# A change to a kernel

A Trainium2 kernel in Tile. Each change is traced through the code before it is run; then its result is given, and at the end why.

## The inputs

From the reference program:

~~~python
kernel_name = 'mk_adj_seq_d2_adj_256_48dfc1'
~~~

The reference program's inputs, by name, type and shape:

~~~text
x: float32 [64, 256, 256]
adj: int32 [64, 256, 256]
L0_gnn_W1: float32 [256, 256]
L0_gnn_a1: float32 [512, 1]
L0_gnn_W2: float32 [256, 256]
L0_gnn_a2: float32 [512, 1]
L0_gnn_w_ff1: float32 [256, 1024]
L0_gnn_b_ff1: float32 [1024]
L0_gnn_w_ff2: float32 [1024, 256]
L0_gnn_b_ff2: float32 [256]
L0_gnn_g_ln1: float32 [256]
L0_gnn_b_ln1: float32 [256]
L0_gnn_g_ln2: float32 [256]
L0_gnn_b_ln2: float32 [256]
L1_gnn_Wq: float32 [256, 256]
L1_gnn_bq: float32 [256]
L1_gnn_Wk: float32 [256, 256]
L1_gnn_bk: float32 [256]
L1_gnn_Wv: float32 [4, 256, 256]
L1_gnn_bv: float32 [4, 256]
L1_gnn_Wo: float32 [256, 256]
L1_gnn_bo: float32 [256]
L1_gnn_W1: float32 [256, 1024]
L1_gnn_b1: float32 [1024]
L1_gnn_W2: float32 [1024, 256]
L1_gnn_b2: float32 [256]
L1_gnn_g1: float32 [256]
L1_gnn_beta1: float32 [256]
L1_gnn_g2: float32 [256]
L1_gnn_beta2: float32 [256]
~~~

## The kernel

This version passes the check below. Parts that the changes do not touch are left out, as marked.

~~~python
import math
from contextlib import ExitStack
import concourse.bass as bass
import concourse.tile as tile
from concourse import mybir
from concourse.masks import make_identity
from concourse._compat import with_exitstack
F32 = mybir.dt.float32
I32 = mybir.dt.int32
AF = mybir.ActivationFunctionType
ALU = mybir.AluOpType
AX = mybir.AxisListType
PSUM = bass.MemoryType.PSUM
P = 128
NEG = -9000000000000000.0
ALPHA = 0.2
# ... lines 17 to 26 left out
):
    nc = tc.nc
    B, N, F = x.shape
    FF = g_wf1.shape[1]
    NR = t_Wv.shape[0]
    H = 8
    DH = F // H
    KB = F // P
    FB = FF // P
    NB = N // P
    G = 2
    T = G * NB
    TN = G * N
    HPB = P // DH
    assert F == 256 and N == 256 and TN == 512 and DH == 32
    const = ctx.enter_context(tc.tile_pool(name="gconst", bufs=1))
    io = ctx.enter_context(tc.tile_pool(name="gio", bufs=2))
    work = ctx.enter_context(tc.tile_pool(name="gwork", bufs=2))
    psum = ctx.enter_context(tc.tile_pool(name="gpsum", bufs=1, space=PSUM))
    ctx.enter_context(nc.allow_non_contiguous_dma(reason="vectors, once"))
    def bank(name):
        return psum.tile([P, 512], F32, tag="g", name=name, bufs=3)
# ... lines 49 to 80 left out
        wt = work.tile([P, KB, F], F32, tag="h1", name=f"{name}wt", bufs=1)
# ... lines 82 to 98 left out
    wf1, wf2 = weight(g_wf1, "wf1"), weight(g_wf2, "wf2")
    bf1 = column(g_bf1, "bf1")
    lg1, lb1 = column(g_g1, "lg1"), column(g_b1, "lb1")
    lg2, lb2 = column(g_g2, "lg2"), column(g_b2, "lb2")
    rg1, rb1, rg2, rb2 = row(g_g1, "rg1"), row(g_b1, "rb1"), row(g_g2, "rg2"), row(g_b2, "rb2")
    rbf2, rbo, rbt2 = row(g_bf2, "rbf2"), row(t_bo, "rbo"), row(t_b2, "rbt2")
    wq, wk, wo = weight(t_Wq, "wq"), weight(t_Wk, "wk"), weight(t_Wo, "wo")
    bq, bk = column(t_bq, "bq"), column(t_bk, "bk")
# ... lines 107 to 111 left out
    b1 = column(t_b1, "b1")
    lg3, lb3 = column(t_g1, "lg3"), column(t_be1, "lb3")
    rg3, rb3, rg4, rb4 = row(t_g1, "rg3"), row(t_be1, "rb3"), row(t_g2, "rg4"), row(t_be2, "rb4")
# ... lines 115 to 117 left out
    def to_features(src, name, scale=None, shift=None):
        dst = work.tile([P, KB, TN], F32, tag="hT", name=name, bufs=3)
        for k in range(KB):
            ps = bank(f"{name}p{k}")
            for t in range(T):
                nc.tensor.transpose(ps[:, t * P:(t + 1) * P], src[:, t, k * P:(k + 1) * P], ident)
            if scale is None:
                nc.vector.tensor_copy(dst[:, k, :], ps)
            else:
                nc.vector.tensor_scalar(dst[:, k, :], ps, scale[:, k:k + 1], shift[:, k:k + 1],
                                        op0=ALU.mult, op1=ALU.add)
        return dst
    def adjacency(u, af):
        aT, off = [], []
# ... lines 132 to 137 left out
            a = work.tile([P, NB * N], F32, tag="aT", name=f"aT{u}_{b}", bufs=4)
# ... lines 139 to 144 left out
    def gat_weighted(u, l, hT, weights, off):
        we, wa = weights
        name = f"{u}_{l}"
        rows = bank(f"rows{name}")
        for k in range(KB):
            nc.tensor.matmul(rows, wa[:, k, :], hT[:, k, :], start=(k == 0), stop=(k == KB - 1))
        wh = work.tile([P, T, F + 1], F32, tag="wh", name=f"wh{name}")
# ... lines 152 to 164 left out
        rz = work.tile([P, T], F32, tag="rz", name=f"rz{name}")
        for b in range(G):
# ... lines 167 to 171 left out
            for t in range(b * NB, (b + 1) * NB):
                nc.scalar.activation(s[:, t, :], s[:, t, :], AF.Exp, bias=nm[:, t:t + 1],
                                     accum_out=z[:, t:t + 1])
# ... lines 175 to 179 left out
    def add_blocks(u, name, y, res, b, lhs, rhs, n):
        ps = bank(f"{name}{u}_{b}")
        for i in range(NB):
            t = b * NB + i
            for k in range(n):
                nc.tensor.matmul(ps[:, i * F:(i + 1) * F], lhs(t, k), rhs(b, k),
                                 start=(k == 0), stop=(k == n - 1))
        bt = slice(b * NB, (b + 1) * NB)
        nc.vector.tensor_tensor(y[:, bt, :].rearrange("p t f -> p (t f)"), ps,
                                res[:, bt, :].rearrange("p t f -> p (t f)"), ALU.add)
    def normed(u, l, y):
        st = work.tile([P, T, 6], F32, tag="st", name=f"st{u}_{l}")
        mv = work.tile([P, T, 2], F32, tag="mv", name=f"mv{u}_{l}")
        ve = work.tile([P, T], F32, tag="ve", name=f"ve{u}_{l}")
        rs = work.tile([P, T], F32, tag="rs", name=f"rs{u}_{l}")
        for t in range(T):
            nc.vector.bn_stats(st[:, t, :], y[:, t, :])
            nc.vector.bn_aggr(mv[:, t, :], st[:, t, :])
        nc.vector.tensor_scalar(ve, mv[:, :, 1], EPS, None, op0=ALU.add)
        nc.gpsimd.tensor_tensor(rs, ve, mhalf, ALU.pow)
        for t in range(T):
            nc.vector.tensor_scalar(y[:, t, :], y[:, t, :], mv[:, t, 0:1], rs[:, t:t + 1],
                                    op0=ALU.subtract, op1=ALU.mult)
        return y
    def affine(u, l, xn, g, b):
        r = work.tile([P, T, F], F32, tag="res", name=f"res{u}_{l}")
        nc.gpsimd.tensor_mul(r, xn, g[:, None, :].to_broadcast([P, T, F]))
        nc.gpsimd.tensor_add(r, r, b[:, None, :].to_broadcast([P, T, F]))
        return r
    def feed_forward(u, l, hT, wi, bi, func, wo_, res):
        h1 = work.tile([P, FB, TN], F32, tag="h1", name=f"h1{u}_{l}", bufs=1)
# ... lines 211 to 221 left out
    def attention(u, hT, aT):
        qk = []
# ... lines 224 to 232 left out
        q, k_ = qk
# ... lines 234 to 245 left out
        def weighted(b, h):
            m, a = divmod(h, HPB)
            hp = slice(a * DH, (a + 1) * DH)
# ... lines 249 to 258 left out
            for i in range(NB):
                nc.scalar.activation(e[:, i, :], ps[:, i, :], AF.Exp, bias=nm[:, 0, i:i + 1],
                                     scale=isd, accum_out=nm[:, 1, i:i + 1])
# ... lines 262 to 264 left out
        def applied(b, h, e, po):
            m, a = divmod(h, HPB)
            hp = slice(a * DH, (a + 1) * DH)
# ... lines 268 to 295 left out
    with tc.For_i(0, B // G, 1) as at:
        u = "g"
        xs, af = load(at)
        aT, off = adjacency(u, af)
        hT = to_features(xs, f"xT{u}")
        att, whs = gat_weighted(u, 0, hT, gat1, off)
        hT = work.tile([P, KB, TN], F32, tag="hT", name=f"gT{u}", bufs=3)
# ... lines 303 to 318 left out
        hT = to_features(xn, f"h1T{u}", lg1, lb1)
# ... lines 320 to 322 left out
        hT = to_features(xn, f"h2T{u}", lg2, lb2)
# ... lines 324 to 330 left out
        hT = to_features(xn, f"h3T{u}", lg3, lb3)
# ... lines 332 to 344 left out
):
    nc = tc.nc
    B, N, F = x.shape
    FF = g_wf1.shape[1]
    H = 8
    DH = F // H
    KB = F // P
    FB = FF // P
    NB = N // P
    G = 2
    T = G * NB
    TN = G * N
    NG = B // G
    HPB = P // DH
    WX = F + 4
    WH = F + 2
    assert F == 256 and N == 256 and TN == 512 and DH == 32
    const = ctx.enter_context(tc.tile_pool(name="const", bufs=1))
    io = ctx.enter_context(tc.tile_pool(name="io", bufs=2))
    work = ctx.enter_context(tc.tile_pool(name="work", bufs=2))
    psum = ctx.enter_context(tc.tile_pool(name="psum", bufs=1, space=PSUM))
    ctx.enter_context(nc.allow_non_contiguous_dma(reason="vectors, once"))
    def bank(name):
        return psum.tile([P, 512], F32, tag="g", name=name, bufs=6)
    Q = P // 32
    def load_x(u):
        xq = io.tile([P, KB, TN], F32, tag="xq", name=f"xq{u}", bufs=1)
        xu = x[G * u:G * (u + 1)].rearrange("b (n r) (k q c) -> q k r (b n) c", r=32, k=KB, c=32)
        for q in range(Q):
            for k in range(KB):
                nc.sync.dma_start(xq[q * 32:(q + 1) * 32, k, :].rearrange("r (n c) -> r n c", c=32), xu[q, k])
        g[u].update(xq=xq)
    def load_rows(u):
        y = io.tile([P, T, F], F32, tag="y", name=f"y{u}", bufs=4)
        nc.sync.dma_start(y, x[G * u:G * (u + 1)].rearrange("b (c p) f -> p (b c) f", p=P))
        g[u].update(y=y)
    def load_adjacency(u):
        aq = io.tile([P, T, N], I32, tag="aq", name=f"aq{u}", bufs=1)
        au = adj[G * u:G * (u + 1)].rearrange("b (n r) (j q c) -> q b r j n c", r=32, j=NB, c=32)
        for q in range(Q):
            for b in range(G):
                nc.sync.dma_start(
                    aq[q * 32:(q + 1) * 32, b * NB:(b + 1) * NB, :].rearrange("r j (n c) -> r j n c", c=32),
                    au[q, b])
        g[u].update(aq=aq)
    def load_first():
        h1 = work.tile([P, FB, TN], F32, tag="h1", name="first", bufs=1)
# ... lines 392 to 405 left out
    lowg = const.tile([P, T], F32, name="lowg")
# ... lines 407 to 414 left out
    def columns(vs, name, queue, tag):
        ns = [v.shape[0] // P for v in vs]
        rows = work.tile([P, KB, TN], F32, tag=tag, name=f"{name}r", bufs=1)[:, 0, 0:P]
        t = const.tile([P, sum(ns)], F32, name=name)
        at, views = 0, []
# ... lines 420 to 423 left out
        ps = bank(f"{name}p")
# ... lines 425 to 433 left out
    def gat_weights():
        w1s = work.tile([P, KB, F], F32, tag="hT", name="gw1")
        nc.scalar.dma_start(w1s, g_W1.rearrange("(c p) f -> p c f", p=P))
        w2e = work.tile([P, KB, WX], F32, tag="wh", name="gw2e")
# ... lines 438 to 466 left out
    wf1, wf2 = weight(g_wf1, "wf1"), weight(g_wf2, "wf2")
    lg1, lb1, bf1, lg2, lb2, bq, bk, lg3, lb3, b1 = columns(
        (g_g1, g_b1, g_bf1, g_g2, g_b2, t_bq, t_bk, t_g1, t_be1, t_b1), "cols", nc.scalar, "q")
    rg1, rb1, rg2, rb2 = row(g_g1, "rg1"), row(g_b1, "rb1"), row(g_g2, "rg2"), row(g_b2, "rb2")
    wq, wk, wo = weight(t_Wq, "wq"), weight(t_Wk, "wk"), weight(t_Wo, "wo")
# ... lines 472 to 478 left out
    rg3, rb3, rg4, rb4 = row(t_g1, "rg3"), row(t_be1, "rb3"), row(t_g2, "rg4"), row(t_be2, "rb4")
    def seven(w, name):
        h = FF // 2
        a11, a12, a21, a22 = (w[:, k, o * h:(o + 1) * h] for o in range(2) for k in range(2))
        s1, s2, s4 = (const.tile([P, h], F32, name=f"{name}s{n}") for n in (1, 2, 4))
        nc.gpsimd.tensor_tensor(s1, a21, a22, ALU.add)
        nc.gpsimd.tensor_tensor(s2, s1, a11, ALU.subtract)
        nc.gpsimd.tensor_tensor(s4, a12, s2, ALU.subtract)
        nc.gpsimd.tensor_tensor(a21, a11, a21, ALU.subtract)
        return a11, a12, a22, s1, s2, a21, s4
    def seven_out(w, name):
        h = F // 2
        b11, b12, b21, b22 = (w[:, k * FB // 2:(k + 1) * FB // 2, o * h:(o + 1) * h]
                              for k in range(2) for o in range(2))
        t1, t2, t4 = (const.tile([P, FB // 2, h], F32, name=f"{name}t{n}") for n in (1, 2, 4))
        nc.gpsimd.tensor_tensor(t1, b12, b11, ALU.subtract)
        nc.gpsimd.tensor_tensor(t2, b22, t1, ALU.subtract)
        nc.gpsimd.tensor_tensor(t4, b21, t2, ALU.subtract)
        nc.gpsimd.tensor_tensor(b12, b22, b12, ALU.subtract)
        return b11, b21, b22, t1, t2, b12, t4
    def shifted(w, blocks, shift, bias, name):
        ps = bank(f"{name}sp{blocks[0]}")
        for f in blocks:
            for k in range(KB):
                nc.tensor.matmul(ps[:, f:f + 1], w[:, k, f * P:(f + 1) * P], shift[:, k:k + 1],
                                 start=(k == 0), stop=(k == KB - 1))
        fs = slice(blocks[0], blocks[-1] + 1)
        nc.vector.tensor_tensor(bias[:, fs], bias[:, fs], ps[:, fs], ALU.add)
# ... lines 507 to 519 stand in the diff
            scaled(w, lg2)
        yield
        ps = bank("rbvp")
        for k in range(KB):
            nc.tensor.matmul(ps, lb2[:, k:k + 1].to_broadcast([P, P]), wv[:, k].rearrange("p r f -> p (r f)"),
                             start=(k == 0), stop=(k == KB - 1))
        nc.vector.tensor_tensor(rbv, rbv, ps, ALU.add)
        scaled(wv.rearrange("p c r f -> p c (r f)"), lg2)
        shifted(w1, range(FB // 2), lb3, b1, "b1")
        yield
        shifted(w1, range(FB // 2, FB), lb3, b1, "b1")
        scaled(w1, lg3)
        w1s.extend(seven(w1, "w1"))
        w2s.extend(seven_out(w2, "w2"))
        yield
    fold = folding()
    rows = work.tile([P, T, 2 * F], F32, tag="v", name="rows", bufs=1)
    for n, (rb, v) in enumerate(((rb1, g_bf2), (rb2, t_bo), (rb3, t_b2))):
        nc.gpsimd.tensor_add(rb, rb, row(v, None, rows[:, n, :F]))
    mark = {}
    def behind(*names):
        stack = ExitStack()
        for n in names:
            stack.enter_context(tc.issue_after(mark[n].ins))
        return stack
    def to_features(src, name):
        dst = work.tile([P, KB, TN], F32, tag="hT", name=name)
        for k in range(KB):
            ps = bank(f"{name}p{k}")
            for t in range(T):
                nc.tensor.transpose(ps[:, t * P:(t + 1) * P], src[:, t, k * P:(k + 1) * P], ident)
            (nc.vector.tensor_copy if k else nc.scalar.copy)(dst[:, k, :], ps)
        return [dst[:, k] for k in range(KB)]
    def adjacency(u, aq):
        aT = work.tile([P, T, N], I32, tag="aT", name=f"aT{u}")
        nc.vector.transpose(aT.rearrange("p t n -> p (t n)"), aq.rearrange("p t n -> p (t n)"))
        return aT
    def normed_features(u, l, xn, natural=False, queues=(nc.sync,)):
        yt = work.tile([P, Q, KB, T, 32], F32, tag="yt", name=f"yt{u}_{l}", bufs=1)
# ... lines 559 to 563 left out
            hT = work.tile([P, KB, TN], F32, tag="hT", name=f"hT{u}_{l}")
# ... lines 565 to 570 left out
        hT = work.tile([P, Q, KB, T, 32], F32, tag="hT", name=f"hT{u}_{l}")
# ... lines 572 to 581 left out
    def early_first(z):
        d = g[z]
        d["aT"] = work.tile([P, T, N], I32, tag="aT", name=f"aT{z}")
        for b in range(G):
# ... lines 586 to 590 left out
            nc.scalar.copy(d["aT"][:, b * NB:(b + 1) * NB, :].rearrange("p t n -> p (t n)"), ps)
        d["xT"] = to_features(d["y"], f"xT{z}")
    def checked(u, aq):
        a = aq.rearrange("p t n -> p (t n)")
        nc.vector.scalar_tensor_tensor(a, a, 1.0, a, op0=ALU.subtract, op1=ALU.mult,
                                       accum_out=other[:, u:u + 1])
    def projected(u, hT, blocks, xp):
        if xp is None:
            xp = work.tile([P, T, WX], F32, tag="wh", name=f"xp{u}")
        for t in blocks:
            ps = bank(f"xpp{u}_{t}")
# ... lines 602 to 604 left out
            nc.scalar.copy(xp[:, t, :], ps[:, :WX])
        return xp
    def score_rows(u, l, wh, c):
        rows = bank(f"rows{u}_{l}")
        for t in range(T):
# ... lines 610 to 637 stand in the diff
        for t in blocks:
            b, i = divmod(t, NB)
            ps = bank(f"hpp{u}_{t}")
            for j in range(NB):
                nc.tensor.matmul(ps[:, :WH], s[:, b * NB + j, i * P:(i + 1) * P],
                                 xp[:, b * NB + j, :WH], start=(j == 0), stop=(j == NB - 1))
            nc.scalar.copy(hp[:, t, :WH], ps[:, :WH])
        return hp
    def add_blocks(u, name, y, b, lhs, rhs, n):
        ps = bank(f"{name}{u}_{b}")
        for i in range(NB):
            t = b * NB + i
            for k in range(n):
                nc.tensor.matmul(ps[:, i * F:(i + 1) * F], lhs(t, k), rhs(b, k),
                                 start=(k == 0), stop=(k == n - 1))
        yb = y[:, b * NB:(b + 1) * NB, :].rearrange("p t f -> p (t f)")
        mark["summed"] = nc.vector.tensor_tensor(yb, ps, yb, ALU.add)
    def normed(u, l, y, blocks=range(T)):
        applied_norm(y, *norm(u, l, y, blocks))
# ... lines 657 to 663 stand in the diff
        for t in blocks:
            nc.vector.bn_stats(st[:, t, :], y[:, t, :])
            nc.vector.bn_aggr(mv[:, t, :], st[:, t, :])
        nc.gpsimd.tensor_scalar(rs[:, bt], mv[:, bt, 1], EPS, 0.0, op0=ALU.add, op1=ALU.add)
        nc.gpsimd.tensor_tensor(rs[:, bt], rs[:, bt], mhalf[:, bt], ALU.pow)
        if l == 3:
            nc.gpsimd.tensor_add(high[:, bt], high[:, bt], mv[:, bt, 0])
        return blocks, mv, rs, nm
    def applied_norm(y, blocks, mv, rs, nm):
        bt = slice(blocks[0], blocks[0] + len(blocks))
        nc.vector.scalar_tensor_tensor(nm[:, bt], mv[:, bt, 0], -1.0, rs[:, bt],
                                       op0=ALU.mult, op1=ALU.mult)
        for t in blocks:
            mark["normed"] = nc.scalar.activation(y[:, t, :], y[:, t, :], AF.Identity,
                                                  bias=nm[:, t:t + 1], scale=rs[:, t:t + 1])
# ... lines 679 to 685 stand in the diff
            return tt[:, n * N:(n + 1) * N].rearrange("p (t a r) -> p t a r", t=NB, r=32)
        def sub(n, x_, y_):
            nc.vector.tensor_tensor(moving(n), x_, y_, ALU.subtract)
        sub(0, quarter[0][1], quarter[0][0])
        sub(1, quarter[1][1], moving(0))
        sub(2, quarter[1][1], quarter[0][1])
        sub(3, quarter[1][0], moving(1))
        halves = range(2)
# ... lines 694 to 700 stand in the diff
                nc.tensor.matmul(ps[:, i * N:(i + 1) * N], w_[:, f * P:(f + 1) * P], m,
                                 start=first and i == 0, stop=True,
                                 skip_group_check=True)
        def pair(ps):
            return ps.rearrange("p (f n) -> p f n", f=2)
        def copied(h, o, b, ps):
            mark["copied"] = nc.scalar.copy(out(h, o, b), pair(ps))
        def added(h, o, b):
            mark["added"] = nc.vector.tensor_tensor(out(h, o, b), pair(one[h]), out(h, o, b), ALU.add)
# ... lines 710 to 716 stand in the diff
            n, h = name[0], "ab".index(name[1])
            if n == "2":
                two[h] = bank(f"h1b{u}_{l}_{h}")
                product(two[h], h, a12, quarter[1][0], True)
                copied(h, 0, 0, two[h])
            elif n == "1":
                one[h] = bank(f"h1a{u}_{l}_{h}")
                product(one[h], h, a11, quarter[0][0], True)
                added(h, 0, 0)
            elif n == "5":
                product(two[h], h, s1, moving(0), True)
                copied(h, 1, 1, two[h])
                mark["fifth"] = mark["copied"]
            elif n == "3":
                product(two[h], h, s4, quarter[1][1], False)
                copied(h, 0, 1, two[h])
            elif n == "6":
                product(one[h], h, s2, moving(1), False)
# ... lines 735 to 741 stand in the diff
            elif n == "s":
                done(h, 1, 1)
            else:
                product(one[h], h, a22, moving(3), False)
                done(h, 1, 0, one[h])
        def steps(names):
# ... lines 748 to 822 stand in the diff
        wvf = wv.rearrange("p c r f -> p c (r f)")
        for t in blocks:
            ps = bank(f"vp{u}_{t}")
            for k in range(KB):
                nc.tensor.matmul(ps, hT[k][:, t * P:(t + 1) * P], wvf[:, k, :],
                                 start=(k == 0), stop=(k == KB - 1))
            nc.vector.tensor_tensor(v[:, t, :], ps, rbv, ALU.add)
        return v
    isd = 1.0 / math.sqrt(DH)
    def weighted(u, b, m, q, k_, aT):
        n = f"{u}_{b}_{m}"
        ps = [bank(f"sp{n}_{a}") for a in range(HPB)]
        for j in range(NB):
            j0 = b * N + j * P
            for a in range(HPB):
                hp = slice(a * DH, (a + 1) * DH)
                nc.tensor.matmul(ps[a][:, j * N:(j + 1) * N], k_[hp, m, j0:j0 + P],
                                 q[hp, m, b * N:(b + 1) * N], start=True, stop=True)
        e = work.tile([P, HPB, NB * N], F32, tag="e", name=f"e{n}")
        ea = work.tile([P, HPB, NB * N], F32, tag="ea", name=f"ea{n}")
        ab = aT[:, b * NB:(b + 1) * NB, :].rearrange("p t n -> p (t n)")
        for a in range(HPB):
            mark[f"exp{b * KB + m}"] = nc.scalar.activation(e[:, a, :], ps[a], AF.Exp, scale=isd)
        return b, m, ab, e, ea
    def masked(b, m, ab, e, ea, pairs=(0, 2)):
        for a in pairs:
            nc.vector.tensor_tensor(ea[:, a:a + 2, :], e[:, a:a + 2, :],
                                    ab[:, None, :].to_broadcast([P, 2, NB * N]), ALU.mult)
    def node_sums(b, m, ab, e, ea):
        es = work.tile([P, HPB, N], F32, tag="es", name=f"es_{b}_{m}")
        mark[f"summed{b * KB + m}"] = nc.vector.tensor_add(es, e[:, :, 0:N], e[:, :, N:2 * N])
        return e, ea, es
    def applied(b, m, v, e, ea, es, po, zo):
        terms = [(j, v[:, b * NB + j, r * F + m * P:r * F + (m + 1) * P], w)
                 for r, w in ((0, e), (1, ea)) for j in range(NB)]
        for n, (j, vs, w) in enumerate(terms):
            for a in range(HPB):
                hp = slice(a * DH, (a + 1) * DH)
                nc.tensor.matmul(po[hp, m * N:(m + 1) * N], vs[:, hp], w[:, a, j * N:(j + 1) * N],
                                 start=(n == 0), stop=(n == len(terms) - 1))
        for a in range(HPB):
# ... lines 864 to 870 stand in the diff
        nc.gpsimd.tensor_add(low, low, rq)
        nc.vector.transpose(rz.rearrange("p (n r) -> p n r", r=32),
                            rq[:, :, None].to_broadcast([P, KB * N // 32, 32]))
        mark[f"divided{b}"] = nc.vector.tensor_tensor(
            oT[:, :, b * N:(b + 1) * N], po.rearrange("p (m n) -> p m n", m=KB),
            rz.rearrange("p (m n) -> p m n", m=KB), ALU.mult)
    def early(z):
        d = g[z]
        xT = work.tile([P, KB, TN], F32, tag="hT", name=f"xT{z}")
        nc.vector.transpose(xT.rearrange("p k n -> p (k n)"), d["xq"].rearrange("p k n -> p (k n)"))
        d["xT"] = [xT[:, k] for k in range(KB)]
    def early_adjacency(z):
        g[z]["aT"] = adjacency(z, g[z]["aq"])
# ... lines 884 to 931 stand in the diff
        affine(y[:, bt, :], rg4, rb4)
        b = slice(G * u + bt.start // NB, G * u + bt.stop // NB)
        nc.sync.dma_start(out[b].rearrange("b (c p) f -> p (b c) f", p=P), y[:, bt, :])
    def finish(u, y, b):
        normed(u, 3, y, range(b * NB, (b + 1) * NB))
        stored(u, y, slice(b * NB, (b + 1) * NB))
    def first_hidden(x_):
        X = g[x_]
        hT = X["hT"]
        if x_ == 0:
# ... lines 942 to 957 stand in the diff
        def scores(n):
            e[n] = weighted(y_, *quads[n], q, k_, Y["aT"])
        def masks(n, *pairs):
            masked(*e[n], *pairs)
        def totals(n):
            e[n] = node_sums(*e[n])
        def sums(n):
            b, m = quads[n]
            if m == 0:
                acc[b] = [psum.tile([P, 512], F32, tag=t_, name=f"{t_}{y_}_{b}") for t_ in ("po", "zo")]
# ... lines 968 to 974 stand in the diff
        def first(names, ends=0):
            if X:
                steps(names)
# ... lines 978 to 988 stand in the diff
            steps = first_hidden(x_) if X else None
            scores(1)
            if Z:
                early(z)
            masks(1)
            totals(1)
            piece()
            sums(0)
            first("2a 1a 5a", 1)
            scores(2)
            sums(1)
            shares(0)
            first("3a 6a", 1)
            masks(2, (0,))
            first("2b 1b")
            masks(2, (2,))
            first("5b 7a 3b ra 6b")
            totals(2)
            first("4a 7b")
            scores(3)
# ... lines 1009 to 1109 stand in the diff
        affine(g[0]["y"], rg1, rb1)
        load_x(2)
# ... lines 1112 to 1120 stand in the diff
        for u in range(NG):
            turn(u, u + 1, u + 2)
    c = work.tile([P, 4], F32, tag="mv", name="checks")
    for n, v in enumerate((low, lowg, high, other)):
        nc.vector.tensor_reduce(c[:, n:n + 1], v, AX.X, ALU.add)
    s = work.tile([P, 1], F32, tag="ve", name="checked")
    nc.vector.tensor_reduce(s, c[:, 0:3], AX.X, ALU.add)
# ... lines 1128 to 1130 left out
    nc.vector.tensor_tensor(good[:, 0:1], good[:, 0:1], good[:, 1:2], ALU.mult)
    ps = bank("goodp")
    nc.tensor.matmul(ps[:1, :1], good[:, 0:1], ones[:, 0:1], start=True, stop=True)
    nc.vector.tensor_scalar(bad, ps[:1, :1], -1.0, float(P), op0=ALU.mult, op1=ALU.add)
# ... lines 1135 to 1150 left out
def kernel(**inputs):
# ... lines 1152 to 1156 left out
    for name in _INS:
        a = _np.ascontiguousarray(inputs[name])
        arrays[f"in_{name}_dram"] = a
        args.append(nc.dram_tensor(f"in_{name}_dram", a.shape, mybir.dt.from_np(a.dtype), kind="ExternalInput").ap())
    shape = inputs["x"].shape
    args.append(nc.dram_tensor("out_0_dram", shape, F32, kind="ExternalOutput").ap())
# ... lines 1163 to 1166 left out
~~~

## The check

Each version is built for the chip and then run in the instruction-level simulator with its race detector on. The run must end, and the outputs must be finite and agree with the reference within bounds. A version can fail by a data race, a semaphore race, a deadlock, NaN or inf, wrong values, a read of memory that it has not written, or a refusal by the build. The simulator fills memory that was never written with NaN and refuses most reads of bytes that still belong to an earlier tile. Tile gives a tile its slot at its first write; tiles of one tag take their slots in the order in which the code first writes them, while other ready work may be reordered; a deadlock over slots is found when the kernel is built.

## Change 1, to the kernel above

~~~diff
--- before.py
+++ after.py
@@ -507,13 +507,14 @@
     def scaled(w, scale):
         for k in range(KB):
             nc.gpsimd.tensor_scalar(w[:, k], w[:, k], scale[:, k:k + 1], 1.0, op0=ALU.mult, op1=ALU.mult)
-    wf1s, w1s, w2s = [], [], []
+    wf1s, wf2s, w1s, w2s = [], [], [], []
     def folding():
         shifted(wf1, range(FB // 2), lb1, bf1, "bf1")
         yield
         shifted(wf1, range(FB // 2, FB), lb1, bf1, "bf1")
         scaled(wf1, lg1)
         wf1s.extend(seven(wf1, "wf1"))
+        wf2s.extend(seven_out(wf2, "wf2"))
         yield
         for w, bias, name in ((wq, bq, "bq"), (wk, bk, "bk")):
             shifted(w, range(KB), lb2, bias, name)
@@ -610,28 +611,37 @@
             nc.tensor.transpose(rows[:, t * P:(t + 1) * P],
                                 wh[:, t, c:c + 1].to_broadcast([P, P]), ident)
         return rows
-    def gat_softmax(u, l, wh, rows, c, aT):
-        name = f"{u}_{l}"
-        s = (work.tile([P, T, N], F32, tag="s", name=f"s{name}", bufs=1) if u > 1 else
-             work.tile([P, 2 * T, N], F32, tag="e", name=f"s{name}")[:, :T])
-        z = work.tile([P, T], F32, tag="z", name=f"z{name}")
-        for b in range(G):
+    class Softmax:
+        def __init__(s, u, l, wh, rows, c):
+            s.u, s.wh, s.rows, s.c = u, wh, rows, c
+            s.s = (work.tile([P, T, N], F32, tag="s", name=f"s{u}_{l}", bufs=1) if u > 1 else
+                   work.tile([P, 2 * T, N], F32, tag="e", name=f"s{u}_{l}")[:, :T])
+            s.z = work.tile([P, T], F32, tag="z", name=f"z{u}_{l}")
+        def block(s, b):
+            return s.s[:, b * NB:(b + 1) * NB, :].rearrange("p t n -> p (t n)")
+        def scores(s, b):
             for t in range(b * NB, (b + 1) * NB):
-                nc.scalar.activation(s[:, t, :], rows[:, b * N:(b + 1) * N], AF.Identity,
-                                     bias=wh[:, t, c:c + 1])
-            sb = s[:, b * NB:(b + 1) * NB, :].rearrange("p t n -> p (t n)")
-            nc.vector.scalar_tensor_tensor(sb, sb, ALPHA, sb, op0=ALU.mult, op1=ALU.max)
-            nc.scalar.activation(sb, sb, AF.Exp)
+                nc.scalar.activation(s.s[:, t, :], s.rows[:, b * N:(b + 1) * N], AF.Identity,
+                                     bias=s.wh[:, t, s.c:s.c + 1])
+            nc.vector.scalar_tensor_tensor(s.block(b), s.block(b), ALPHA, s.block(b), op0=ALU.mult, op1=ALU.max)
+        def exp(s, b):
+            nc.scalar.activation(s.block(b), s.block(b), AF.Exp)
+        def masks(s, b):
             for t in range(b * NB, (b + 1) * NB):
-                nc.vector.scalar_tensor_tensor(s[:, t, :], s[:, t, :], 1.0, aT[:, t, :],
-                                               op0=ALU.mult, op1=ALU.mult,
-                                               accum_out=z[:, t:t + 1])
-        nc.vector.reciprocal(z, z)
-        nc.gpsimd.tensor_add(lowg, lowg, z)
-        return s, z
-    def scaled_rows(wh, z, w):
-        for t in range(T):
-            mark["scaled"] = nc.scalar.activation(wh[:, t, :w], wh[:, t, :w], AF.Copy, scale=z[:, t:t + 1])
+                nc.vector.scalar_tensor_tensor(s.s[:, t, :], s.s[:, t, :], 1.0, g[s.u]["aT"][:, t, :],
+                                               op0=ALU.mult, op1=ALU.mult, accum_out=s.z[:, t:t + 1])
+        def shares(s):
+            nc.vector.reciprocal(s.z, s.z)
+            nc.gpsimd.tensor_add(lowg, lowg, s.z)
+        def all(s):
+            for b in range(G):
+                s.scores(b)
+                s.exp(b)
+                s.masks(b)
+            s.shares()
+        def scaled(s, w):
+            for t in range(T):
+                nc.scalar.activation(s.wh[:, t, :w], s.wh[:, t, :w], AF.Copy, scale=s.z[:, t:t + 1])
     def gat_first(u, s, xp, hp=None, blocks=range(T)):
         if hp is None:
             hp = work.tile([P, T, WX], F32, tag="wh", name=f"hp{u}")
@@ -657,7 +667,7 @@
     def norm(u, l, y, blocks=range(T)):
         n, t0 = f"{u}_{l}_{blocks[0]}", blocks[0]
         bt = slice(t0, t0 + len(blocks))
-        st = work.tile([P, T, 6], F32, tag="st", name=f"st{n}")
+        st = work.tile([P, T, 6], F32, tag="st", name=f"st{n}", bufs=1)
         mv = work.tile([P, T, 2], F32, tag="mv", name=f"mv{n}")
         rs = work.tile([P, T], F32, tag="rs", name=f"rs{n}")
         nm = work.tile([P, T], F32, tag="nm", name=f"nm{n}")
@@ -679,7 +689,7 @@
     def affine(y, g_, b_):
         nc.vector.tensor_mul(y, y, g_[:, None, :].to_broadcast(list(y.shape)))
         nc.vector.tensor_add(y, y, b_[:, None, :].to_broadcast(list(y.shape)))
-    def hidden_seven(u, l, hT, w, bi, func, h1, tt):
+    def hidden_seven(u, l, hT, w, bi, func, d, tt):
         a11, a12, a22, s1, s2, s3, s4 = w
         quarter = [[hT[k][:, b * NB:(b + 1) * NB] for b in range(G)] for k in range(KB)]
         def moving(n):
@@ -694,7 +704,7 @@
         one, two = ([None, None] for _ in halves)
         def out(h, o, b):
             f = o * FB // 2 + 2 * h
-            return h1[:, f:f + 2, b * N:(b + 1) * N]
+            return d["h1"][:, f:f + 2, b * N:(b + 1) * N]
         def product(ps, h, w_, m, first):
             for i in range(2):
                 f = 2 * h + i
@@ -710,7 +720,7 @@
         def done(h, o, b, ps=None):
             for i in range(2):
                 f = o * FB // 2 + 2 * h + i
-                y = h1[:, f, b * N:(b + 1) * N]
+                y = d["h1"][:, f, b * N:(b + 1) * N]
                 nc.scalar.activation(y, y if ps is None else ps[:, i * N:(i + 1) * N], func,
                                      bias=bi[:, f:f + 1])
         def step(name):
@@ -735,7 +745,7 @@
                 added(h, 0, 1)
             elif n == "r":
                 for f in range(2 * h, 2 * h + 2):
-                    nc.scalar.activation(h1[:, f, :], h1[:, f, :], func, bias=bi[:, f:f + 1])
+                    nc.scalar.activation(d["h1"][:, f, :], d["h1"][:, f, :], func, bias=bi[:, f:f + 1])
             elif n == "7":
                 product(one[h], h, s3, moving(2), False)
                 added(h, 1, 1)
@@ -748,75 +758,55 @@
             for name in names.split():
                 step(name)
         return steps
-    def hidden_out_block(u, l, y, h1, wo_, t):
-        b, i = divmod(t, NB)
-        if i == 0:
-            hidden_ps[u, l] = bank(f"yfp{l}_{u}_{b}")
-        ps = hidden_ps[u, l]
-        for k in range(FB):
-            nc.tensor.matmul(ps[:, i * F:(i + 1) * F], h1[:, k, t * P:(t + 1) * P], wo_[:, k, :],
-                             start=(k == 0), stop=(k == FB - 1))
-        if i == NB - 1:
-            yb = y[:, b * NB:(b + 1) * NB, :].rearrange("p t f -> p (t f)")
-            nc.vector.tensor_tensor(yb, ps, yb, ALU.add)
-    def hidden_out_seven(u, l, y, h1, w, s1, s2, s3, s4):
-        b11, b21, b22, t1, t2, t3, t4 = w
-        K2, F2 = FB // 2, F // 2
-        a11, a12, a21, a22 = (h1[:, k * K2:(k + 1) * K2, b * N:(b + 1) * N]
-                              for b in range(2) for k in range(2))
-        nc.vector.tensor_tensor(s1, a21, a22, ALU.add)
-        nc.vector.tensor_tensor(s2, s1, a11, ALU.subtract)
-        nc.vector.tensor_tensor(s4, a12, s2, ALU.subtract)
-        mark["quarters"] = nc.vector.tensor_tensor(s3, a11, a21, ALU.subtract)
-        def product(ps, a, w_, first):
+    class HiddenOut:
+        def __init__(s, u, l, y, h1, w, sums):
+            K2 = FB // 2
+            s.n, s.y, s.w, s.s = f"{l}_{u}", y, w, sums
+            s.a = [h1[:, k * K2:(k + 1) * K2, b * N:(b + 1) * N] for b in range(2) for k in range(2)]
+            s.ps = {}
+        def sums(s, *which):
+            a11, a12, a21, a22 = s.a
+            s1, s2, s3, s4 = s.s
+            for n in which:
+                o, x_, y_, op = ((s1, a21, a22, ALU.add), (s2, s1, a11, ALU.subtract),
+                                 (s3, a11, a21, ALU.subtract), (s4, a12, s2, ALU.subtract))[n - 1]
+                mark["quarters"] = nc.vector.tensor_tensor(o, x_, y_, op)
+        def product(s, n):
+            b11, b21, b22, t1, t2, t3, t4 = s.w
+            K2, F2 = FB // 2, F // 2
+            if n in (1, 2, 5):
+                s.ps[n] = bank(f"yf{n}_{s.n}")
+            for old, new in ((1, 6), (6, 7), (7, 4), (5, 3)):
+                if n == new:
+                    s.ps[n] = s.ps[old]
+            a, w_ = {1: (s.a[0], b11), 2: (s.a[1], b21), 5: (s.s[0], t1), 6: (s.s[1], t2),
+                     3: (s.s[3], b22), 7: (s.s[2], t3), 4: (s.a[3], t4)}[n]
             for i in range(NB):
                 for k in range(K2):
-                    nc.tensor.matmul(ps[:, i * F2:(i + 1) * F2], a[:, k, i * P:(i + 1) * P], w_[:, k, :],
-                                     start=first and i == 0 and k == 0, stop=True, skip_group_check=True)
-        def added(b, o, ps):
-            yq = y[:, b * NB:(b + 1) * NB, o * F2:(o + 1) * F2]
-            nc.vector.tensor_tensor(yq, ps[:, :F].rearrange("p (i f) -> p i f", i=NB), yq, ALU.add)
-        n = f"{l}_{u}"
-        one = bank(f"yf1{n}")
-        product(one, a11, b11, True)
-        added(0, 0, one)
-        yield
-        two = bank(f"yf3{n}")
-        product(two, s1, t1, True)
-        added(1, 1, two)
-        yield
-        ps = bank(f"yf2{n}")
-        product(ps, a12, b21, True)
-        added(0, 0, ps)
-        yield
-        product(one, s2, t2, False)
-        added(0, 1, one)
-        yield
-        product(two, s4, b22, False)
-        added(0, 1, two)
-        yield
-        product(one, s3, t3, False)
-        added(1, 1, one)
-        yield
-        product(one, a22, t4, False)
-        added(1, 0, one)
-        yield
-    hidden_ps = {}
-    def hidden_out(u, l, y, h1, wo_):
-        for t in range(T):
-            hidden_out_block(u, l, y, h1, wo_, t)
-    def queries_keys(u, hT):
-        qk = []
-        for w, c, name in ((wq, bq, "q"), (wk, bk, "k")):
-            d = work.tile([P, KB, TN], F32, tag=name, name=f"{name}{u}", bufs=1)
-            for m in range(KB):
-                ps = bank(f"{name}p{u}_{m}")
-                for k in range(KB):
-                    nc.tensor.matmul(ps, w[:, k, m * P:(m + 1) * P], hT[k],
-                                     start=(k == 0), stop=(k == KB - 1))
-                nc.scalar.activation(d[:, m, :], ps, AF.Identity, bias=c[:, m:m + 1])
-            qk.append(d)
-        return qk
+                    nc.tensor.matmul(s.ps[n][:, i * F2:(i + 1) * F2], a[:, k, i * P:(i + 1) * P], w_[:, k, :],
+                                     start=n in (1, 2, 5) and i == 0 and k == 0, stop=True,
+                                     skip_group_check=True)
+        def add(s, n):
+            b, o = {1: (0, 0), 2: (0, 0), 5: (1, 1), 6: (0, 1), 3: (0, 1), 7: (1, 1), 4: (1, 0)}[n]
+            F2 = F // 2
+            yq = s.y[:, b * NB:(b + 1) * NB, o * F2:(o + 1) * F2]
+            nc.vector.tensor_tensor(yq, s.ps[n][:, :F].rearrange("p (i f) -> p i f", i=NB), yq, ALU.add)
+        def __call__(s, *which):
+            for n in which:
+                s.product(n)
+                s.add(n)
+    def out_sums(u, l):
+        two = [work.tile([P, HPB, NB * N], F32, tag=t, name=f"{t}q{u}_{l}") for t in ("e", "ea")]
+        return [t[:, :, i * N:(i + 1) * N] for t in two for i in range(2)]
+    def projection(u, hT, name, w, c):
+        d = work.tile([P, KB, TN], F32, tag=name, name=f"{name}{u}", bufs=1)
+        def step(m):
+            ps = bank(f"{name}p{u}_{m}")
+            for k in range(KB):
+                nc.tensor.matmul(ps, w[:, k, m * P:(m + 1) * P], hT[k],
+                                 start=(k == 0), stop=(k == KB - 1))
+            nc.scalar.activation(d[:, m, :], ps, AF.Identity, bias=c[:, m:m + 1])
+        return d, step
     def values(u, hT, blocks, v=None):
         if v is None:
             v = work.tile([P, T, 2 * F], F32, tag="v", name=f"v{u}", bufs=1)
@@ -864,7 +854,7 @@
             nc.tensor.matmul(zo[a * DH:(a + 1) * DH, m * N:(m + 1) * N], ones, es[:, a, :],
                              start=True, stop=True)
     def divided(u, b, po, zo, oT):
-        rz = work.tile([P, KB * N], F32, tag="rz", name=f"rz{u}_{b}", bufs=1)
+        rz = work.tile([P, KB * N], F32, tag="s" if u < NG - 1 else "yt", name=f"rz{u}_{b}", bufs=1)
         rq = work.tile([P, KB * N // 32], F32, tag="rq", name=f"rq{u}_{b}")
         nc.vector.transpose(rz, zo)
         nc.vector.reciprocal(rq, rz.rearrange("p (n r) -> p n r", r=32)[:, :, 0])
@@ -884,48 +874,42 @@
     def project(z, blocks=range(T)):
         d = g[z]
         d["xp"] = projected(z, d["xT"], blocks, d.get("xp"))
-    def first_rows(z):
-        g[z]["rows"] = score_rows(z, 0, g[z]["xp"], F + 2)
+    def first_scores(z):
+        d = g[z]
+        d["m"] = Softmax(z, 0, d["xp"], score_rows(z, 0, d["xp"], F + 2), F + 3)
+    def second_scores(z):
+        d = g[z]
+        d["m"] = Softmax(z, 1, d["hp"], score_rows(z, 1, d["hp"], F), F + 1)
     def first_softmax(z):
+        first_scores(z)
+        g[z]["m"].all()
+        g[z]["m"].scaled(WH)
+    def second_softmax(z):
+        second_scores(z)
+        g[z]["m"].all()
+        g[z]["m"].scaled(F)
+    def first_sums(z, blocks=range(T)):
         d = g[z]
-        d["s"], d["z"] = gat_softmax(z, 0, d["xp"], d["rows"], F + 3, d["aT"])
-    def first_scaled(z):
-        scaled_rows(g[z]["xp"], g[z]["z"], WH)
-    def first_scores(z):
-        first_rows(z)
-        first_softmax(z)
-        first_scaled(z)
-    def second_rows(z):
-        g[z]["rows"] = score_rows(z, 1, g[z]["hp"], F)
-    def second_softmax(z):
+        d["hp"] = gat_first(z, d["m"].s, d["xp"], None if blocks[0] == 0 else d["hp"], blocks)
+    def second_sums(z):
         d = g[z]
-        d["s"], d["z"] = gat_softmax(z, 1, d["hp"], d["rows"], F + 1, d["aT"])
-        scaled_rows(d["hp"], d["z"], F)
-    def second_scores(z):
-        second_rows(z)
-        second_softmax(z)
-    def second_sums(x_, on_tensor=False):
-        d = g[x_]
-        s, hp, y = d["s"], d["hp"], d["y"]
         for b in range(G):
-            add_blocks(x_, "ygp", y, b,
-                       lambda t, k: s[:, t // NB * NB + k, t % NB * P:(t % NB + 1) * P],
-                       lambda b, k: hp[:, b * NB + k, :F], NB)
-        normed(x_, 0, y)
-        if on_tensor:
-            next(fold)
-        d["hT"] = to_features(y, f"h1T{x_}") if on_tensor else normed_features(x_, 0, y)
+            add_blocks(z, "ygp", d["y"], b,
+                       lambda t, k: d["m"].s[:, t // NB * NB + k, t % NB * P:(t % NB + 1) * P],
+                       lambda b, k: d["hp"][:, b * NB + k, :F], NB)
     left = []
-    def out_pieces(u, y, h1, last):
+    def out_pieces(u, y, h1):
         if u == NG - 2:
             s = [work.tile([P, T, N], F32, tag="s", name=f"sq{u}", bufs=1),
                  work.tile([P, T, WX], F32, tag="wh", name=f"wq{u}")[:, :, :N]]
             s += [io.tile([P, T, N], F32, tag=t, name=f"sq{u}_{t}", bufs=1) for t in ("xq", "aq")]
         else:
-            s = [work.tile([P, HPB, NB * N], F32, tag=t, name=f"{t}q{u}")[:, :, i * N:(i + 1) * N]
-                 for t in ("e", "ea") for i in range(2)]
-        for n, _ in enumerate(hidden_out_seven(u, 1, y, h1, w2s, *s)):
-            if last and n in (4, 6):
+            s = out_sums(u, 1)
+        end = HiddenOut(u, 1, y, h1, w2s, s)
+        end.sums(1, 2, 4, 3)
+        for n, p in enumerate((1, 5, 2, 6, 3, 7, 4)):
+            end(p)
+            if n in (4, 6):
                 finish(u, y, n // 6)
             yield
     def stored(u, y, bt):
@@ -942,16 +926,17 @@
             hT = [h.rearrange("p (t a r) -> p t a r", t=T, r=32) for h in hT]
         X["h1"] = work.tile([P, FB, TN], F32, tag="h1", name=f"h1{x_}_0", bufs=1)
         tt = work.tile([P, Q, KB, T, 32], F32, tag="yt", name=f"tt{x_}_0", bufs=1)
-        return hidden_seven(x_, 0, hT, wf1s, bf1, AF.Relu, X["h1"],
+        return hidden_seven(x_, 0, hT, wf1s, bf1, AF.Relu, X,
                             tt.rearrange("p q k t r -> p (q k t r)"))
     def piece():
         if left:
             next(left[0], None)
     def turn(y_, x_, z):
         Y, X, Z = (g.get(u) for u in (y_, x_, z))
-        hT = Y["hT"]
-        q, k_ = queries_keys(y_, hT)
+        hT, y = Y["hT"], Y["y"]
         quads = [(b, m) for b in range(G) for m in range(KB)]
+        q, query = projection(y_, hT, "q", wq, bq)
+        k_, key = projection(y_, hT, "k", wk, bk)
         oT = q
         acc = [None] * G
         e = {}
@@ -968,7 +953,6 @@
             applied(b, m, v, *e.pop(n), *acc[b])
         def shares(b):
             divided(y_, b, *acc[b], oT)
-        y = Y["y"]
         def out_(b):
             add_blocks(y_, "yop", y, b, lambda t, k: oT[:, k, t * P:(t + 1) * P],
                        lambda b, k: wo[:, k, :], KB)
@@ -978,11 +962,21 @@
             else:
                 for _ in range(ends):
                     piece()
-        scores(0)
-        if z + 1 < NG:
-            load_x(z + 1)
-        with tc.manual_schedule(engines={getattr(mybir.EngineType, n) for n in
-                                         ("PE", "SP", "DVE", "Activation")[:4 if X else 2]}):
+        order = tc.manual_schedule(engines={getattr(mybir.EngineType, n) for n in
+                                            ("PE", "SP", "DVE", "Activation")[:4 if X else 2]})
+        with order:
+            query(0)
+            query(1)
+            if X:
+                applied_norm(X["y"], *X.pop("n"))
+            key(0)
+            key(1)
+            if X:
+                X["hT"] = normed_features(x_, 0, X["y"])
+                affine(X["y"], rg1, rb1)
+            scores(0)
+            if z + 1 < NG:
+                load_x(z + 1)
             masks(0)
             totals(0)
             v = values(y_, hT, range(T))
@@ -1009,101 +1003,146 @@
             first("sa rb sb", 2)
             masks(3)
             totals(3)
-            sums(2)
-            last = norm(waiting[0][0], 3, waiting[0][1]) if waiting else None
             if Z:
                 project(z, range(0, T // 2))
             first("4b")
+            sums(2)
             sums(3)
+            last = norm(waiting[0][0], 3, waiting[0][1]) if waiting else None
             shares(1)
             out_(0)
             piece()
             if Z:
                 project(z, range(T // 2, T))
+            if X:
+                out = HiddenOut(x_, 0, X["y"], X["h1"], wf2s, out_sums(x_, 0))
+                out.sums(1, 2)
             out_(1)
             if Z:
-                first_rows(z)
+                first_scores(z)
             if waiting:
                 applied_norm(waiting[0][1], *last)
-            normed(y_, 2, y)
+            n = norm(y_, 2, y)
+            if X:
+                out.product(1)
+                out.sums(4, 3)
+            applied_norm(y, *n)
             if Z:
                 early_adjacency(z)
-        if X:
-            hT = normed_features(y_, 2, y, queues=(nc.sync, nc.scalar))
-        if Z:
-            with behind("transposed", "placed"):
-                first_softmax(z)
-        if X:
-            affine(X["y"], rg1, rb1)
-        else:
-            piece()
-            hT = to_features(y, f"h3T{y_}")
-            hT = [h.rearrange("p (t a r) -> p t a r", t=T, r=32) for h in hT]
-        affine(y, rg3, rb3)
-        if X:
-            hidden_out(x_, 0, X["y"], X["h1"], wf2)
-        h1 = work.tile([P, FB, TN], F32, tag="h1", name=f"h1{y_}_1", bufs=1)
-        tt = work.tile([P, HPB, NB * N], F32, tag="e", name=f"tt{y_}_1")
-        second = hidden_seven(y_, 1, hT, w1s, b1, AF.Gelu, h1, tt.rearrange("p a n -> p (a n)"))
-        second("2a 1a 2b 1b 5a 5b")
-        if Z:
-            with behind("copied"):
-                first_scaled(z)
-        second("3a 3b 6a ra 6b rb")
-        if Z:
-            Z["hp"] = gat_first(z, Z["s"], Z["xp"], None, range(0, T // 2))
-        second("7a sa 7b sb")
-        if Z:
-            gat_first(z, Z["s"], Z["xp"], Z["hp"], range(T // 2, T))
-        second("4a 4b")
-        if X:
-            with behind("fifth"):
-                normed(x_, 1, X["y"])
-            X["hT"] = (normed_features(x_, 1, X["y"], natural=True) if Z
-                       else to_features(X["y"], f"h2T{x_}"))
-        if Z:
+            if X:
+                out.product(2)
+                hT = normed_features(y_, 2, y, queues=(nc.sync, nc.scalar))
+                out.add(1)
+                out.add(2)
+            else:
+                piece()
+                hT = to_features(y, f"h3T{y_}")
+                hT = [h.rearrange("p (t a r) -> p t a r", t=T, r=32) for h in hT]
+                affine(y, rg3, rb3)
+            if X:
+                out(5)
+            if Z:
+                Z["m"].scores(0)
+            if X:
+                out(6)
+            if Z:
+                Z["m"].scores(1)
+                Z["m"].exp(0)
+                Z["m"].exp(1)
+            if X:
+                out(3)
+            tt = work.tile([P, HPB, NB * N], F32, tag="e", name=f"tt{y_}_1")
+            second = hidden_seven(y_, 1, hT, w1s, b1, AF.Gelu, Y, tt.rearrange("p a n -> p (a n)"))
+            if X:
+                out(7)
+            if Z:
+                Z["m"].masks(0)
+            if X:
+                out(4)
+            h1 = Y["h1"] = work.tile([P, FB, TN], F32, tag="h1", name=f"h1{y_}_1", bufs=1)
+            second("2a 1a")
+            if Z:
+                Z["m"].masks(1)
+                Z["m"].shares()
+            second("2b 1b")
+            if X:
+                n = norm(x_, 1, X["y"])
+            second("5a 5b")
+            if Z:
+                Z["m"].scaled(WH)
+            second("3a 3b 6a 6b")
+            if waiting:
+                stored(*waiting.pop(), slice(0, T))
+            if z + 1 < NG:
+                load_rows(z + 1)
+            if X:
+                applied_norm(X["y"], *n)
+            if Z:
+                first_sums(z, range(0, T // 2))
+            second("ra rb 7a 7b")
+            if Z:
+                X["hT"] = normed_features(x_, 1, X["y"], natural=True)
+                first_sums(z, range(T // 2, T))
+            if X:
+                affine(y, rg3, rb3)
+            second("sa sb 4a 4b")
+            if X and not Z:
+                X["hT"] = to_features(X["y"], f"h2T{x_}")
+            if y_ >= NG - 2:
+                pieces = out_pieces(y_, y, h1)
+                if X:
+                    left.append(pieces)
+                    affine(X["y"], rg2, rb2)
+                else:
+                    for _ in pieces:
+                        pass
+                return
+            second_scores(z)
+            out = HiddenOut(y_, 1, y, h1, w2s, out_sums(y_, 1))
+            out.product(1)
+            out.sums(1, 2)
+            Z["m"].scores(0)
+            out.add(1)
+            out.product(2)
+            Z["m"].scores(1)
+            Z["m"].exp(0)
+            Z["m"].exp(1)
+            out.sums(4, 3)
+            out.add(2)
+            out(5)
+            Z["m"].masks(0)
+            out(6)
+            Z["m"].masks(1)
+            Z["m"].shares()
+            Z["m"].scaled(F)
+            out(3)
+            affine(X["y"], rg2, rb2)
+            out(7)
             checked(z, Z["aq"])
-        if z + 1 < NG:
-            load_adjacency(z + 1)
-        if waiting:
-            with behind("added"):
-                stored(*waiting.pop(), slice(0, T))
-        if z + 1 < NG:
-            load_rows(z + 1)
-        if Z:
-            second_rows(z)
-        pieces = out_pieces(y_, y, h1, y_ >= NG - 2)
-        if y_ == NG - 2:
-            left.append(pieces)
-            affine(X["y"], rg2, rb2)
-            return
-        for n, _ in enumerate(pieces):
-            if Z and n == 2:
-                second_softmax(z)
-            if Z and n == 5:
-                second_sums(z)
-        if not X:
-            return
-        with behind("summed", "quarters"):
-            affine(X["y"], rg2, rb2)
-        waiting.append((y_, y))
+            if z + 1 < NG:
+                load_adjacency(z + 1)
+            second_sums(z)
+            Z["n"] = norm(z, 0, Z["y"])
+            out(4)
+            waiting.append((y_, y))
     waiting = []
-    def first_sums(z):
-        g[z]["hp"] = gat_first(z, g[z]["s"], g[z]["xp"])
     with tc.manual_schedule(engines={mybir.EngineType.PE, mybir.EngineType.SP}):
-        for stage in (early_first, project, first_scores):
+        for stage in (early_first, project, first_softmax):
             stage(0)
         early_first(1)
         next(fold)
-        for stage in (project, first_scores):
+        for stage in (project, first_softmax):
             stage(1)
         first_sums(0)
         next(fold)
-        second_scores(0)
+        second_softmax(0)
         first_sums(1)
         next(fold)
-        second_scores(1)
-        second_sums(0, on_tensor=True)
+        second_softmax(1)
+        second_sums(0)
+        normed(0, 0, g[0]["y"])
+        next(fold)
+        g[0]["hT"] = to_features(g[0]["y"], "h1T0")
         with behind("summed"):
             for u in range(2):
                 checked(u, g[u]["aq"])
@@ -1112,9 +1151,12 @@
         load_rows(2)
         load_adjacency(2)
         first_hidden(0)("2a 1a 2b 1b 5a 5b 3a 3b 6a ra 6b rb 7a sa 7b sb 4a 4b")
-        hidden_out(0, 0, g[0]["y"], g[0]["h1"], wf2)
+        first = HiddenOut(0, 0, g[0]["y"], g[0]["h1"], wf2s, out_sums(0, 0))
+        first.sums(1, 2, 4, 3)
+        first(1, 2, 5, 6, 3, 7, 4)
         normed(0, 1, g[0]["y"])
         second_sums(1)
+        g[1]["n"] = norm(1, 0, g[1]["y"])
         g[0]["hT"] = to_features(g[0]["y"], "h2T0")
         affine(g[0]["y"], rg2, rb2)
         next(fold)
~~~

### Trace

1. The hunks, in order:
- `folding` adds `seven_out(wf2, "wf2")`: three const tiles, with `b12` rewritten in place.
- `gat_softmax`/`scaled_rows` become class `Softmax` (tags `s`, `e`, `z`).
- `st` goes to `bufs=1`.
- `hidden_seven` takes a dict `d` and looks up `d["h1"]` late.
- The hidden output becomes class `HiddenOut` (banks of tag `g`, sums in `e`/`ea`). `queries_keys` becomes `projection`.
- `rz` moves to tag `s`, or `yt` for the last group.
- The stage helpers and `out_pieces` are rewritten.
- The whole `turn` goes inside `manual_schedule`. The start-up code follows suit.

2. `seven_out(wf2)` timing. Are `wf2s` filled before `first = HiddenOut(0, 0, ...)`? `next(fold)` runs after `project(1)`'s predecessor `early_first(1)`, after `first_sums(0)`, after `first_sums(1)`, after `normed(0, 0, ...)`, and at the end: five calls for five yields. The second fills `wf1s` and `wf2s`, long before use. No printed use of plain `wf2` remains, so rewriting `b12` harms nobody.

3. Arithmetic of `HiddenOut`. Old products: a11·b11, s1·t1, a12·b21, s2·t2, s4·b22, s3·t3, a22·t4. The dict gives 1:(a11,b11), 5:(s1,t1), 2:(a12,b21), 6:(s2,t2), 3:(s4,b22), 7:(s3,t3), 4:(a22,t4): equal. The chain `((1, 6), (6, 7), (7, 4), (5, 3))` carries bank 1 through 6, 7, 4 and bank 5 into 3, as `one` and `two` did. Targets in `add` match: (0,0),(0,0),(1,1),(0,1),(0,1),(1,1),(1,0). `sums(1, 2, 4, 3)` writes s1, s2, s4, s3, each after its inputs; `sums(1,2)` then `sums(4,3)` keeps that order.

4. Bank bits. Only n in (1,2,5) with i=0, k=0 starts. The Trainium skill (PSUM) says that a first matmul clears the bits of the whole bank on its quadrants, so i=1 overwrites and 6, 7, 4 add. Does an accumulation overtake the DVE read of the partial? `out.add(1)` stands before `out(6)` in both places, on the same tile, so the tile dependence orders them.

5. `d["h1"]`. `hidden_seven(..., Y, ...)` is built while `Y["h1"]` is still the old tile, but its immediate work is only `sub`, which touches `tt` and `hT`. `Y["h1"]` is replaced before `second("2a 1a")`. The new tile (tag `h1`, one slot) is first written after `out(4)`, the last product on `X["h1"]`. In the last turn the seven generator steps are counted: one after `totals(1)`, 1+1+2 from `first(..., ends)`, one after `out_(0)`, one in the `else`: 7, so `h1` of NG-2 is free by then.

6. Slot order, since four engines now keep program order.
- `hT`, two slots: Y's tile is last read by `values`; `early(z)` then writes `xT`; X's tile is last read at `first("4b")`, then `normed_features(y_, 2)`; `xT` is last read by the second `project`, then `normed_features(x_, 1)`. Next turn's first takes the slot freed by `second("... 4b")`. Each release precedes the next first write.
- `e`: quads 0..3 use A,B,A,B; `out_sums(x_,0)` A after `sums(2)`; `tt` B after `sums(3)`; `out_sums(y_,1)` A after `out(6)`. Closed.
- `s`: `rz` of `shares(0)` and `shares(1)`, then the first softmax, read until the second `first_sums`, then the second softmax, read until `second_sums`. In turn NG-1 the slot holds the pieces' `sq`, and there `rz` uses `yt`, which nobody printed writes in that turn.
- `wh`: xp(z) follows the old xp and hp(z) the old hp, whose last reader is the earlier `second_sums`.

7. `load_x(z + 1)` precedes `early(z)`, yet `xq` has one slot and `early(z)` reads the old `xq`. Does SP wait on a DVE transpose that waits on SP? Before `early(z)` the DVE needs the `normed_features(x_, 0)` transfers (for `tt`'s slot and X's `hT`); these stand before `load_x` on SP. `values`, which frees Y's `hT`, needs no SP transfer that stands behind `load_x`. So SP merely waits; the cycle does not close.

8. Remaining SP traffic: `stored(waiting)` precedes `load_rows(z + 1)`, and four `y` slots hold y_, x_, z and the waiting one. `load_adjacency(z + 1)` follows `checked` and `early_adjacency`, both readers of `aq`.

9. Banks, six of tag `g`. After `key`, `scores(0)` takes four. At `scores(2)`, `one[0]` and `two[0]` are held: 6. At `scores(3)` only `one[1]` remains: 5. Around the output: `rows`, 1, 2, 5: four. In `second("2b 1b")`: four, all `out` banks read by then. In `first_sums`: two `one` banks plus one or two. In `second_sums`: one bank held plus `ygp`. No overflow.

10. Norm state. `X.pop("n")` finds `g[1]["n"]` at turn 0 and `Z["n"]` later, including x_=NG-1 from turn NG-3. Tags `mv`, `rs` hold at most two. `st` is written and read by DVE and dies inside `norm`; the tile dependence covers the single slot. `affine(X["y"], rg1, rb1)` follows the feature read and precedes `out.add(1)`; `rg3` and `rg2` likewise.

11. Softmax details: `scaled(WH)` scales columns below 258, while scores use 258 and 259; `scaled(F)` likewise leaves 256, 257 alone. `scores` reads `rows` before the bank is released. `g[s.u]["aT"]` is written by `early_adjacency(z)` or `early_first` first. Inside `turn`, `out` shadows the DRAM AP, but `stored` is defined outside and keeps its own.

12. Space: FB=8 from the sum tiles. `work` large tags: 16384+8192+8320+4096+16384+16384+8192+4096+8192+8192+8192 = 106624; `io` 24576; visible const about 80416, with the new 6144. Sum 211616, small tiles about 1050, against about 212,800 usable. Little remains; `rz` gave back 2048 and `st` 96. Some constants lie in left-out lines, so the total is not exact.

13. Left-out lines of `normed_features` hide whether a removed mark such as `"scaled"` is consulted; no printed line does so. The riskiest access is the one-slot `xq` load placed before its reader, closed by the SP order in step 7. Space is the residual risk. The forecast is that the version passes.

Verdict before the run: it passes the check (chance of passing: 77 in 100).

### Result

The version passed the check.

## Why change 1 passed

A near version deadlocked:

~~~text
DeadlockException: Deadlock detected!
Tile eq0_0_622 (needed by I-626, InstTensorTensor from kernel.py::773) is waiting for a slot of tag 'e' of pool 'work' (bufs=2); all of that tag's slots are held by eq0_0_621, s1_1_455.
If the tiles on a line above must be live at the same time, raise bufs= for their tag or give some of them another tag.
  line 1205, in kernel: with tile.TileContext(nc) as tc:
~~~

From that version to this one:

~~~diff
--- before.py
+++ after.py
@@ -797,6 +797,6 @@
                 s.add(n)
     def out_sums(u, l):
-        return [work.tile([P, HPB, NB * N], F32, tag=t, name=f"{t}q{u}_{l}")[:, :, i * N:(i + 1) * N]
-                for t in ("e", "ea") for i in range(2)]
+        two = [work.tile([P, HPB, NB * N], F32, tag=t, name=f"{t}q{u}_{l}") for t in ("e", "ea")]
+        return [t[:, :, i * N:(i + 1) * N] for t in two for i in range(2)]
     def projection(u, hT, name, w, c):
         d = work.tile([P, KB, TN], F32, tag=name, name=f"{name}{u}", bufs=1)
@@ -964,5 +964,5 @@
                     piece()
         order = tc.manual_schedule(engines={getattr(mybir.EngineType, n) for n in
-                                            ("PE", "SP", "DVE", "Activation")[:3]})
+                                            ("PE", "SP", "DVE", "Activation")[:4 if X else 2]})
         with order:
             query(0)
~~~

The near version broke the slot count of tag `e`, which has two slots. `out_sums` now reads `two = [work.tile(...) for t in ("e", "ea")]`: one tile per tag, each cut into two `N`-wide slices, four sums in all.

The near version's comprehension put `work.tile` under `for t in ("e", "ea") for i in range(2)`, so it made four tiles, two of each tag, and used one slice of each. At start-up `HiddenOut(0, 0, ..., out_sums(0, 0))` then needed two slots of `e` at once, while `s1_1`, the softmax tile of group 1 (tag `e` because `u > 1` is false), held one until `second_sums(1)`. That call stands after `first(1, 2, 5, 6, 3, 7, 4)`. The message says just this: `eq0_0_622` waits, and the slots are held by `eq0_0_621` and `s1_1_455`.

With one `e` tile, `s1_1` and the sums tile fill the two slots exactly. The deciding rule, that live tiles of a tag may not exceed `bufs`, is in the message.

The second hunk, `[:4 if X else 2]` against `[:3]`, concerns which engines keep program order inside `turn`; the message names a start-up tile and does not bear on it.

On a chip. No chip run of this version is shown, and a pass in the simulator leaves that open.

The trace in hindsight. The forecast was right. Step 6 came nearest: it walked `e` inside `turn` ("Closed."), but not the start-up, where `s1_1` shares the tag with the sums of group 0; that tight place was not examined.

Step 6's opening, "since four engines now keep program order", is false for the last turn: `[:4 if X else 2]` gives PE and SP alone when `X` is missing. Step 6 also names the wrong last reader of `hT`, harmlessly: step `4` multiplies `a22` by `moving(3)`, which lies in `tt`, so the last products on an `hT` tile are those of `3b` with `quarter[1][1]`, in `first("5b 7a 3b ra 6b")` and `second("3a 3b 6a 6b")`, and the slots are free earlier than it says.

The pass settles the slot and space doubts in steps 6, 7 and 12. Steps 12 and 13 rested partly on left-out lines, as they say.

To carry over. When a helper makes tiles inside a comprehension, count the `tile` calls per tag at every call site, start-up included, and add the tiles of that tag still awaiting a later reader before comparing with `bufs`.
